# A change to a kernel

A Trainium2 kernel in raw Bass for eight cores. Each change is traced through the code before it is run; then its result is given, and at the end why.

## The inputs

From the reference program:

~~~python
kernel_name = 'mk_recurrent_d1_jaxref_2048_7b313b'
~~~

The reference program's inputs, by name, type and shape, before any split over the cores:

~~~text
L0_attn_x: float32 [2, 4096, 2048]
L0_attn_Wq: float32 [2048, 2048]
L0_attn_bq: float32 [2048]
L0_attn_Wk: float32 [2048, 2048]
L0_attn_bk: float32 [2048]
L0_attn_Wv: float32 [2048, 2048]
L0_attn_bv: float32 [2048]
L0_attn_Wo: float32 [2048, 2048]
L0_attn_bo: float32 [2048]
L0_ffn_SU_ug: float32 [2048]
L0_ffn_SU_dp: float32 [8192]
L0_ffn_Wscale_ug: float32 [16384]
L0_ffn_Wscale_dp: float32 [2048]
L0_ffn_W_up: float32 [8192, 2048]
L0_ffn_W_gate: float32 [8192, 2048]
L0_ffn_W_down: float32 [2048, 8192]
~~~

## The kernel

This version passes the check below. Parts that the changes do not touch are left out, as marked.

~~~python
import math
import numpy as np
import concourse.bass as bass
import concourse.mybir as mybir
from concourse.bass_utils import run_bass_kernel_spmd
F32 = mybir.dt.float32
F16 = mybir.dt.float16
BF16 = mybir.dt.bfloat16
AF = mybir.ActivationFunctionType
ALU = mybir.AluOpType
NEG_BIG = -60000.0
BAND_TH = 100.0
def alibi_slopes(n):
    def pow2_slopes(n):
        start = 2 ** (-(2 ** -(math.log2(n) - 3)))
        return [start * start ** i for i in range(n)]
    if math.log2(n).is_integer():
        return pow2_slopes(n)
    c = 2 ** math.floor(math.log2(n))
    return pow2_slopes(c) + alibi_slopes(2 * c)[::2][: n - c]
class Cfg:
    def __init__(self, S=4096, E=2048, I=8192):
        self.S, self.E, self.I = S, E, I
        self.QG = 256
        self.H = E // 128
        self.FT = E // 128
        self.IT = I // 128
        self.TOKF = S // 4
# ... lines 29 to 31 left out
        self.CS = 32
# ... lines 33 to 41 left out
    def grp(self, j, r):
        return 4 * j + (r if j % 2 == 0 else 3 - r)
def build_mwin(cfg, r):
    cols = []
    for j in range(cfg.NSLOT):
        g0 = cfg.grp(j, r) * cfg.QG
        w = np.arange(cfg.mw_w[j])[None, :]
        p = np.arange(128)[:, None]
        dist = g0 + w - (cfg.caps[j] - 1) * 128 - p
        cols.append(np.where(dist >= 0, -dist, NEG_BIG))
    return np.ascontiguousarray(np.concatenate(cols, axis=1).astype(np.float32))
def build_h128():
    h = np.array([[1.0]], dtype=np.float32)
    for _ in range(7):
        h = np.block([[h, h], [h, -h]])
    return h.astype(np.float32)
class Tick:
    def __init__(self, eng, sem):
        self.eng, self.sem, self.n = eng, sem, 0
    def after(self, ins):
        self.n += 1
        ins.then_inc(self.sem, 1)
        self.eng.wait_ge(self.sem, self.n)
def ln_plan(NSLAB_A, NSLAB_F):
    order = []
    step = NSLAB_A // max(1, NSLAB_F // 2)
    fi = NSLAB_A
    for a in range(NSLAB_A):
        order.append(a)
        if (a + 1) % step == 0 and fi < NSLAB_A + NSLAB_F:
            order += [fi, fi + 1]
            fi += 2
    pos = {s: p for p, s in enumerate(order)}
    n = len(order)
    pre, mid = [], []
    head, tail = 0, 0
    first = [("h", 0), ("h", 1), ("t", 0)]
    head, tail = 2, 1
    for k in range(NSLAB_A):
        steps = []
        while head <= min(n - 1, pos[k] + 2):
            while tail <= head - 2:
                steps.append(("t", tail))
                tail += 1
            steps.append(("h", head))
            head += 1
        pre.append(steps)
        m = []
        while tail < head and (order[tail] >= NSLAB_A or order[tail] <= k + 1):
            m.append(tail)
            tail += 1
        mid.append(m)
    pre[0] = first + [s for s in pre[0]]
    last = [("t", t) for t in range(tail, n)]
    assert head == n
    return order, pos, pre, mid, last
def build_program(cfg):
    S, E, I, QG = cfg.S, cfg.E, cfg.I, cfg.QG
    FT, IT, H = cfg.FT, cfg.IT, cfg.H
    NSLOT, CS = cfg.NSLOT, cfg.CS
    TOKF = cfg.TOKF
    NSLAB_A = S // 128
    NSLAB_F = TOKF // 128
    NSLAB = NSLAB_A + NSLAB_F
    FH = TOKF // 2
    ITQ = IT // 4
    THN = max(1, TOKF // 512)
    TCH = TOKF // THN
    UPC = max(1, TOKF // 512)
    UCH = TOKF // UPC
    nst1 = int(math.log2(FT))
    nst2 = int(math.log2(IT))
    NSL = TOKF // CS
    KT = S // 128
    VCH = E // 512
    QCH = TOKF // 512 if TOKF >= 512 else 1
    QW = min(512, TOKF)
    MWTOT = sum(cfg.mw_w)
    nc = bass.Bass("TRN2", target_bir_lowering=False)
    din = lambda n, sh: nc.dram_tensor(n, sh, F32, kind="ExternalInput").ap()
# ... lines 122 to 132 left out
    mwin_d = din("mwin", [128, MWTOT])
    su_ug_d = din("su_ug", [E])
    su_dp_d = din("su_dp", [I])
    wsc_d = din("wsc", [2 * I])
    wdp_d = din("wdp", [E])
    wupT_d = din("wupT", [E, I])
    wgT_d = din("wgT", [E, I])
    wdT_d = din("wdT", [I, E])
    h128_d = din("h128", [128, 128])
    out_d = nc.dram_tensor("out", [E, TOKF], F32, kind="ExternalOutput").ap()
    k_dram = nc.dram_tensor("k_scr", [H, 128, S], BF16, kind="Internal").ap()
    v_dram = nc.dram_tensor("v_scr", [S, E], BF16, kind="Internal").ap()
    s_dram = nc.dram_tensor("s_scr", [E, TOKF], BF16, kind="Internal").ap()
    BASE0 = ((int(nc.sbuf_base) + 63) // 64) * 64
    def at(name, shape, dt, o):
        return nc.alloc_sbuf_tensor_at(name, shape, dt, offset=BASE0 + o).ap()
    _o = [0]
    def cst(name, shape, dt):
        o = (_o[0] + 63) // 64 * 64
        ap = at(name, shape, dt, o)
        _o[0] = o + int(np.prod(shape[1:])) * mybir.dt.size(dt)
        return ap
    ones1_b = cst("ones1_b", [1, 128], BF16)
    ones128_b = cst("ones128_b", [128, 1], BF16)
    ones1_f = cst("ones1_f", [1, 128], F32)
    h128_b = cst("h128_b", [128, 128], BF16)
    su_ug_l = cst("su_ug_l", [128, FT], F32)
    su_dp_l = cst("su_dp_l", [128, IT], F32)
    upvec = cst("upvec", [128, IT], F32)
    gatevec = cst("gatevec", [128, IT], F32)
    dnvec = cst("dnvec", [128, FT], F32)
    bq_l = cst("bq_l", [128, H], F32)
    bk_l = cst("bk_l", [128, H], F32)
# ... lines 166 to 182 left out
    sz_U4 = ITQ * TOKF * 2
# ... lines 184 to 188 left out
    szD = max(5 * FT * 256,
              E * 4,
              3 * FT * 256 + 2 * TOKF * 4,
              3 * 1024)
    A = R0
    B = A + szA
    Cr = B + szB
    D = Cr + szC
    TOP = D + szD
    LIMIT = 229300 - BASE0 - 1024
# ... lines 199 to 218 left out
    wv_b = at("wv_b", [128, FT * E], BF16, B)
    q_sb = at("q_sb", [128, H * TOKF], BF16, B)
    OT_sb = at("OT_sb", [128, H * NSLOT * QG], BF16, B + H * TOKF * 2)
    Us = [at("U0", [128, ITQ * TOKF], BF16, A),
          at("U1", [128, ITQ * TOKF], BF16, A + sz_U4),
          at("U2", [128, ITQ * TOKF], BF16, B),
          at("U3", [128, ITQ * TOKF], BF16, B + sz_U4)]
    xnTf = at("xnTf", [128, FT * TOKF], BF16, Cr)
    C1 = at("C1", [128, IT * CS], F32, Cr)
    C2 = at("C2", [128, IT * CS], F32, Cr + IT * CS * 4)
    p4c = Cr + 2 * IT * CS * 4
    g_st = at("g_st", [128, 2 * FH], BF16, p4c)
    ss_st = at("ss_st", [128, 2 * FH], BF16, p4c + FH * 4)
    xf_st = at("xf_st", [128, 2 * FH], F32, p4c + FH * 8)
    o_st = at("o_st", [128, 2 * FH], F32, p4c + FH * 16)
# ... lines 234 to 240 left out
    wring = [at(f"wring{i}", [128, FT * 128], BF16, D + i * FT * 256)
             for i in range(3)]
    A_st = at("A_st", [128, TOKF], F32, D + 3 * FT * 256)
    B_st = at("B_st", [128, TOKF], F32, D + 3 * FT * 256 + TOKF * 4)
    K2 = next(k for k in (4, 2, 1)
              if IT % k == 0 and 4 * k * 1024 <= szD)
    NWDR = 5 if 5 * K2 * 1024 <= szD else 4
    wdring = [at(f"wdring{i}", [128, K2 * 512], BF16, D + i * K2 * 1024)
              for i in range(NWDR)]
    assert NWDR * K2 * 1024 <= szD
    def Uap(it, c0, w):
        t = Us[it // ITQ]
        base = (it % ITQ) * TOKF
        return t[:, base + c0: base + c0 + w]
    pb = [nc.alloc_psum_tensor(f"pb{i}", [128, 512], F32).ap() for i in range(8)]
    nc.sbuf_base = BASE0 + ((TOP + 63) // 64) * 64
    blk = nc.Block()
    blk.__enter__()
    S_NAMES = ("c0", "h128", "ones", "wkd", "vec0", "slmm", "slo", "bvmm", "bvB",
               "xt0", "xt1", "sq", "sqmm", "rows", "var", "sd", "rstd", "bc", "bcev", "xnt", "dch",
               "kmm", "kev", "kd0", "kd1", "vmm", "vev", "vd0", "vd1", "wqd", "qmm", "qev", "mwd",
               "kh0", "kh1", "vh0", "vh1", "st", "al", "ex", "pv", "rcp", "rbm", "rbc", "oev",
               "wod", "womm", "woev", "sp0", "sp1", "su", "h1mm", "xhev",
               "wu0", "wu1", "wu2", "ugmm", "ugev", "u", "h2mm", "h2ev", "z",
               "wd0", "wd1", "wd2", "wd3", "wd4", "dnmm", "gs", "ld0", "ld1", "comb", "out0", "out1")
    sem = {n: nc.alloc_semaphore("s_" + n) for n in S_NAMES}
    order, posA, pre, mid, last = ln_plan(NSLAB_A, NSLAB_F)
# ... lines 268 to 273 left out
    NG = g
    head_end = [tasks[(h + 1) * NSLOT - 1][4] + tasks[(h + 1) * NSLOT - 1][3] for h in range(H)]
    mw_base = [sum(cfg.mw_w[:j]) for j in range(NSLOT)]
    PV_LA = 3
    nch = max(1, FH // 512)
    wch = FH // nch
    NX = 2 * FT * nch
    NUG = 2 * IT
    NH2 = IT * UPC
    NLD = IT // K2
    NEOG = FT // 4
    NQ = H * QCH
    NOUT = 2 * FT
    def kd_total(par):
        return 16 * (NSLAB_A // 2)
    def vd_total(par):
        return 16 * NSLAB_A * VCH // 2
    @blk.sync
    def sync_program(sp):
        for dst, src in [
            (su_ug_l, su_ug_d.rearrange("(t p) -> p t", p=128)),
            (su_dp_l, su_dp_d.rearrange("(t p) -> p t", p=128)),
            (upvec, wsc_d[0:I].rearrange("(t p) -> p t", p=128)),
            (gatevec, wsc_d[I:2 * I].rearrange("(t p) -> p t", p=128)),
            (dnvec, wdp_d.rearrange("(t p) -> p t", p=128)),
# ... lines 299 to 303 left out
        ]:
            sp.dma_start(dst[:], src, allow_slow_non_contiguous=True).then_inc(sem["c0"], 16)
        sp.wait_ge(sem["kd0"], kd_total(0))
        sp.wait_ge(sem["kd1"], kd_total(1))
        sp.wait_ge(sem["vd0"], vd_total(0))
        sp.wait_ge(sem["vd1"], vd_total(1))
        sp.wait_ge(sem["mwd"], 16)
        for h in range(H):
            hp = h % 2
            if h >= 2:
                sp.wait_ge(sem["pv"], head_end[h - 2])
            sp.dma_start(kh[hp][:], k_dram[h, :, :]).then_inc(sem["kh%d" % hp], 16)
            sp.dma_start(vh[hp].rearrange("p (t d) -> p t d", t=KT),
                         v_dram[:, h * 128:h * 128 + 128].rearrange("(t p) d -> p t d", p=128),
                         ).then_inc(sem["vh%d" % hp], 16)
        for gc in range(NOUT):
            ps, eo, par = gc // FT, gc % FT, gc % 2
            sp.wait_ge(sem["comb"], gc + 1)
            sp.dma_start(out_d[eo * 128:(eo + 1) * 128, ps * FH:(ps + 1) * FH],
                         res_st[:, par * FH:(par + 1) * FH]).then_inc(sem["out%d" % par], 16)
        sp.wait_ge(sem["out0"], 16 * (NOUT // 2))
        sp.wait_ge(sem["out1"], 16 * (NOUT // 2))
    @blk.gpsimd
    def gpsimd_program(gp):
        gp.dma_start(h128_b[:], h128_d[:]).then_inc(sem["h128"], 16)
        gp.memset(ones1_b[:], 1.0)
        gp.memset(ones128_b[:], 1.0)
        gp.memset(ones1_f[:], 1.0).then_inc(sem["ones"], 1)
        gp.dma_start(wk_b.rearrange("p (t d) -> p t d", t=FT),
                     wkT_d.rearrange("(t p) d -> p t d", p=128)).then_inc(sem["wkd"], 16)
        gp.dma_start(wv_b.rearrange("p (t d) -> p t d", t=FT),
                     wvT_d.rearrange("(t p) d -> p t d", p=128)).then_inc(sem["wkd"], 16)
        gp.wait_ge(sem["bvB"], VCH)
        for p in range(NSLAB):
            slab = order[p]
            src = xfT_d if slab >= NSLAB_A else xT_d
            c = (slab - NSLAB_A if slab >= NSLAB_A else slab) * 128
            if p >= 2:
                gp.wait_ge(sem["xnt"], p - 1)
            gp.dma_start(xTb[p % 2].rearrange("p (t c) -> p t c", t=FT),
                         src[:, c:c + 128].rearrange("(t p) c -> p t c", p=128),
                         ).then_inc(sem["xt%d" % (p % 2)], 16)
        gp.wait_ge(sem["vmm"], NSLAB_A * VCH)
        gp.dma_start(wq_b.rearrange("p (t d) -> p t d", t=FT),
                     wqT_d.rearrange("(t p) d -> p t d", p=128)).then_inc(sem["wqd"], 16)
        gp.wait_ge(sem["qev"], NQ)
        gp.dma_start(mwin_s[:], mwin_d[:]).then_inc(sem["mwd"], 16)
        gp.wait_ge(sem["oev"], H * NSLOT)
        gp.dma_start(wo_b.rearrange("p (t d) -> p t d", t=FT),
                     woT_d.rearrange("(t p) d -> p t d", p=128)).then_inc(sem["wod"], 16)
        gp.wait_ge(sem["womm"], NSLOT * FT)
        for n in range(NUG):
            it, slot = n // 2, n % 3
            wd = wupT_d if n % 2 == 0 else wgT_d
            if n >= 3:
                gp.wait_ge(sem["ugmm"], n - 2)
            gp.dma_start(wring[slot].rearrange("p (t c) -> p t c", t=FT),
                         wd[:, it * 128:it * 128 + 128].rearrange("(t p) c -> p t c", p=128),
                         ).then_inc(sem["wu%d" % slot], 16)
        gp.wait_ge(sem["u"], IT)
        for n in range(2 * NEOG * NLD):
            eog, it4, slot = (n // NLD) % NEOG, n % NLD, n % NWDR
            if n >= NWDR:
                gp.wait_ge(sem["dnmm"], n - NWDR + 1)
            gp.dma_start(wdring[slot].rearrange("p (b c) -> p b c", b=K2),
                         wdT_d[it4 * K2 * 128:(it4 + 1) * K2 * 128, eog * 512:eog * 512 + 512].rearrange(
                             "(b p) c -> p b c", p=128)).then_inc(sem["wd%d" % slot], 16)
    @blk.tensor
    def tensor_program(pe):
        pe.wait_ge(sem["c0"], 160)
        pe.wait_ge(sem["ones"], 1)
        pe.matmul(pb[6][:, 0:H], ones1_f[:], slopes_r[:], start=True, stop=True).then_inc(sem["slmm"], 1)
        for ch in range(VCH):
            if ch >= 1:
                pe.wait_ge(sem["bvB"], ch)
            pe.matmul(pb[7][:, 0:512], ones1_f[:], bv_r[0:1, ch * 512:(ch + 1) * 512],
                      start=True, stop=True).then_inc(sem["bvmm"], 1)
        def ln_head(p):
            par = p % 2
# ... lines 383 to 389 left out
            for ft in range(FT):
                ins = pe.matmul(pb[0][0:1, 128:256], ones128_b[:], sq_scr[:, ft * 128:ft * 128 + 128],
                                start=(ft == 0), stop=(ft == FT - 1))
            ins.then_inc(sem["sqmm"], 1)
        def ln_tail(p):
            par = p % 2
            pe.wait_ge(sem["rstd"], p + 1)
            if p >= 1:
                pe.wait_ge(sem["bcev"], p)
            pe.matmul(pb[1][:, 0:128], ones1_f[:], rstd_row[0:1, par * 128:par * 128 + 128], start=True, stop=True)
            pe.matmul(pb[1][:, 128:256], ones1_f[:], mrstd_row[0:1, par * 128:par * 128 + 128],
                      start=True, stop=True).then_inc(sem["bc"], 1)
        for k in range(NSLAB_A):
            for kind, p in pre[k]:
# ... lines 404 to 410 left out
            for hch in range(H):
# ... lines 412 to 414 left out
                for ft in range(FT):
                    ins = pe.matmul(pb[2 + hch % 2][:, 0:128],
                                    wk_b[:, (ft * H + hch) * 128:(ft * H + hch) * 128 + 128],
                                    xb[:, ft * 128:ft * 128 + 128], start=(ft == 0), stop=(ft == FT - 1))
                ins.then_inc(sem["kmm"], 1)
                if hch == 1:
                    for p in mid[k]:
                        ln_tail(p)
            for vch in range(VCH):
# ... lines 424 to 426 left out
                for ft in range(FT):
                    ins = pe.matmul(pb[4 + vch % 2][:, 0:512], xb[:, ft * 128:ft * 128 + 128],
                                    wv_b[:, ft * E + vch * 512:ft * E + vch * 512 + 512],
                                    start=(ft == 0), stop=(ft == FT - 1))
                ins.then_inc(sem["vmm"], 1)
        for kind, p in last:
            ln_tail(p)
# ... lines 434 to 436 left out
        for k2 in range(NQ):
# ... lines 438 to 440 left out
            for ft in range(FT):
                ins = pe.matmul(pb[2 + k2 % 2][:, 0:QW],
                                wq_b[:, (ft * H + hch) * 128:(ft * H + hch) * 128 + 128],
                                xnTf[:, ft * TOKF + u * QW:ft * TOKF + u * QW + QW],
                                start=(ft == 0), stop=(ft == FT - 1))
            ins.then_inc(sem["qmm"], 1)
        pe.wait_ge(sem["qev"], NQ)
        def pv(hj, idx):
            h, j, cap, W, g0 = tasks[hj]
            par, hp, e4, rho = hj % 2, h % 2, (g0 + idx) % 4, cap - W + idx
            pe.wait_ge(sem["ex"], g0 + idx + 1)
            if idx == 0:
                pe.wait_ge(sem["vh%d" % hp], 16 * (h // 2 + 1))
                if hj >= 2:
                    pe.wait_ge(sem["oev"], hj - 1)
            pe.matmul(pb[4 + par][:, 0:QG], vh[hp][:, rho * 128:rho * 128 + 128], ETs[e4][:],
                      start=(idx == 0), stop=(idx == W - 1))
            pe.matmul(pb[6 + par][0:1, 0:QG], ones128_b[:], ETs[e4][:],
                      start=(idx == 0), stop=(idx == W - 1)).then_inc(sem["pv"], 1)
        def row_bcast(hj):
            par = hj % 2
            pe.wait_ge(sem["rcp"], hj + 1)
            pe.matmul(pb[6 + par][:, 0:QG], ones1_f[:], rinv2[0:1, par * QG:par * QG + QG],
                      start=True, stop=True).then_inc(sem["rbm"], 1)
        for hj in range(H * NSLOT):
            h, j, cap, W, g0 = tasks[hj]
            hp = h % 2
            for idx in range(W):
# ... lines 469 to 474 left out
                pe.matmul(pb[g % 4][:, 0:QG], kh[hp][:, rho * 128:rho * 128 + 128],
                          q_sb[:, h * TOKF + j * QG:h * TOKF + j * QG + QG],
                          start=True, stop=True).then_inc(sem["st"], 1)
                if idx == 2 and hj >= 1:
                    row_bcast(hj - 1)
# ... lines 480 to 486 left out
        for kk in range(NSLOT * FT):
# ... lines 488 to 490 left out
            for ein in range(H):
                ins = pe.matmul(pb[6 + par][:, 0:QG],
                                wo_b[:, (ein * FT + eo) * 128:(ein * FT + eo) * 128 + 128],
                                OT_sb[:, (ein * NSLOT + j) * QG:(ein * NSLOT + j) * QG + QG],
                                start=(ein == 0), stop=(ein == H - 1))
            ins.then_inc(sem["womm"], 1)
        pe.wait_ge(sem["h128"], 16)
        for gk in range(NX):
            hh, k = gk // (FT * nch), gk % (FT * nch)
            if k == 0:
                pe.wait_ge(sem["su"], (hh + 1) * (nst1 + 1))
            if gk >= 2:
                pe.wait_ge(sem["xhev"], gk - 1)
            pe.matmul(pb[gk % 2][:, 0:wch], h128_b[:], F2b[:, k * wch:k * wch + wch],
                      start=True, stop=True).then_inc(sem["h1mm"], 1)
        pe.wait_ge(sem["xhev"], NX)
        for n in range(NUG):
            it, ki, slot = n // 2, n % 2, n % 3
            bk0 = (0 if it % 2 == 0 else 4) + 2 * ki
            pe.wait_ge(sem["wu%d" % slot], 16 * (n // 3 + 1))
            if n >= 4:
                pe.wait_ge(sem["ugev"], n - 3)
            for ft in range(FT):
                for u in range(UPC):
                    ins = pe.matmul(pb[bk0 + u][:, 0:UCH], wring[slot][:, ft * 128:ft * 128 + 128],
                                    xnTf[:, ft * TOKF + u * UCH:ft * TOKF + u * UCH + UCH],
                                    start=(ft == 0), stop=(ft == FT - 1))
            ins.then_inc(sem["ugmm"], 1)
        pe.wait_ge(sem["ugev"], NUG - 2)
        for k in range(NH2):
            it, u = k // UPC, k % UPC
            pe.wait_ge(sem["u"], it + 1)
            if k >= 4:
                pe.wait_ge(sem["h2ev"], k - 3)
            pe.matmul(pb[k % 4][:, 0:UCH], h128_b[:], Uap(it, u * UCH, UCH),
                      start=True, stop=True).then_inc(sem["h2mm"], 1)
        for n in range(2 * NEOG * NLD):
            g2, it4, slot = n // NLD, n % NLD, n % NWDR
            ps = g2 // NEOG
            pe.wait_ge(sem["wd%d" % slot], 16 * (n // NWDR + 1))
            if it4 == 0:
                pe.wait_ge(sem["z"], NSL // 2 if ps == 0 else NSL)
                if g2 >= 2:
                    pe.wait_ge(sem["gs"], 4 * (g2 - 1))
            for iti in range(K2):
                it = it4 * K2 + iti
                for e4 in range(4):
                    ins = pe.matmul(pb[(g2 % 2) * 4 + e4][:, 0:FH],
                                    wdring[slot][:, iti * 512 + e4 * 128:iti * 512 + e4 * 128 + 128],
                                    Uap(it, ps * FH, FH), start=(it == 0), stop=(it == IT - 1))
            ins.then_inc(sem["dnmm"], 1)
    @blk.vector
    def vector_program(dv):
        own = Tick(dv, sem["dch"])
        dv.wait_ge(sem["c0"], 160)
        inv1 = 1.0 / math.sqrt(E)
        own.after(dv.tensor_scalar(upvec[:], upvec[:], inv1, None, ALU.mult))
# ... lines 548 to 567 left out
        def ln_tail(p):
# ... lines 569 to 573 left out
            for ft in range(FT):
# ... lines 575 to 578 left out
                if ft < FT - 1:
                    own.after(ins)
            ins.then_inc(sem["xnt"], 1)
            dv.wait_ge(sem["xnt"], p + 1)
        for k in range(NSLAB_A):
# ... lines 584 to 599 left out
        for kind, p in last:
            ln_tail(p)
        def row_recip(hj):
            par = hj % 2
            h, j, cap, W, g0 = tasks[hj]
            dv.wait_ge(sem["pv"], g0 + W)
            if hj >= 2:
                dv.wait_ge(sem["rbm"], hj - 1)
            dv.reciprocal(rinv2[0:1, par * QG:par * QG + QG], pb[6 + par][0:1, 0:QG]).then_inc(sem["rcp"], 1)
        def row_scale(hj):
            par = hj % 2
            h, j = tasks[hj][0:2]
            dv.wait_ge(sem["rbc"], hj + 1)
            o = (h * NSLOT + j) * QG
            dv.tensor_mul(OT_sb[:, o:o + QG], pb[4 + par][:, 0:QG],
                          rbB2[:, par * QG:par * QG + QG]).then_inc(sem["oev"], 1)
        dv.wait_ge(sem["mwd"], 16)
        dv.wait_ge(sem["slo"], 1)
        for hj in range(H * NSLOT):
            h, j, cap, W, g0 = tasks[hj]
            for idx in range(W):
                g = g0 + idx
                coff = mw_base[j] + (W - 1 - idx) * 128
                dv.wait_ge(sem["st"], g + 1)
                dv.scalar_tensor_tensor(pb[g % 4][:, 0:QG], mwin_s[:, coff:coff + QG], slopes_l[:, h:h + 1],
                                        pb[g % 4][:, 0:QG], ALU.mult, ALU.add).then_inc(sem["al"], 1)
# ... lines 626 to 631 left out
        for hh in range(2):
# ... lines 633 to 635 left out
            for ft in range(FT):
                ins = dv.tensor_scalar(Fbuf[:, ft * FH:(ft + 1) * FH],
                                       xnTf[:, ft * TOKF + hh * FH:ft * TOKF + hh * FH + FH],
                                       su_ug_l[:, ft:ft + 1], None, ALU.mult)
            ins.then_inc(sem["su"], 1)
            src, dst = Fbuf, F2buf
            for st in range(nst1):
# ... lines 643 to 645 left out
                d4 = dd.rearrange("p (g two w) -> p g two w", two=2, w=d * FH)
                dv.wait_ge(sem["su"], hh * (nst1 + 1) + st + 1)
                dv.tensor_add(d4[:, :, 0, :], s4[:, :, 0, :], s4[:, :, 1, :])
                dv.tensor_sub(d4[:, :, 1, :], s4[:, :, 0, :], s4[:, :, 1, :]).then_inc(sem["su"], 1)
                src, dst = dst, src
        for it in range(IT):
            dv.wait_ge(sem["ugev"], 2 * it + 2)
            dv.tensor_mul(Uap(it, 0, TOKF), A_st[:], B_st[:]).then_inc(sem["u"], 1)
        dv.wait_ge(sem["h2ev"], NH2)
        dv.wait_ge(sem["ugmm"], NUG)
        q = ITQ
        for sl in range(NSL):
            sl0 = sl * CS
            if sl:
                dv.wait_ge(sem["z"], sl)
            c3 = C1.rearrange("p (t c) -> p t c", c=CS)
            for half, (ua, ub) in enumerate(((Us[0], Us[2]), (Us[1], Us[3]))):
                a = ua.rearrange("p (t c) -> p t c", c=TOKF)[:, :, sl0:sl0 + CS]
                b = ub.rearrange("p (t c) -> p t c", c=TOKF)[:, :, sl0:sl0 + CS]
                dv.tensor_add(c3[:, half * q:(half + 1) * q, :], a, b)
                ins = dv.tensor_sub(c3[:, 2 * q + half * q:2 * q + (half + 1) * q, :], a, b)
            own.after(ins)
            src, dst = C1, C2
            for st in range(nst2 - 2, -1, -1):
                d = 1 << st
                if st:
                    s4 = src.rearrange("p (g two w) -> p g two w", two=2, w=d * CS)
                    d4 = dst.rearrange("p (g two w) -> p g two w", two=2, w=d * CS)
                    dv.tensor_add(d4[:, :, 0, :], s4[:, :, 0, :], s4[:, :, 1, :])
                    own.after(dv.tensor_sub(d4[:, :, 1, :], s4[:, :, 0, :], s4[:, :, 1, :]))
                    src, dst = dst, src
            s4 = src.rearrange("p (g two w) -> p g two w", two=2, w=CS)
            for uq in range(4):
                utv = Us[uq].rearrange("p (t two c) -> p t two c", two=2, c=TOKF)[:, :, :, sl0:sl0 + CS]
                gg = uq * (ITQ // 2)
                dv.tensor_add(utv[:, :, 0, :], s4[:, gg:gg + ITQ // 2, 0, :], s4[:, gg:gg + ITQ // 2, 1, :])
                ins = dv.tensor_sub(utv[:, :, 1, :], s4[:, gg:gg + ITQ // 2, 0, :], s4[:, gg:gg + ITQ // 2, 1, :])
            ins.then_inc(sem["z"], 1)
        for gc in range(NOUT):
            par = gc % 2
            s = slice(par * FH, (par + 1) * FH)
            dv.wait_ge(sem["gs"], gc + 1)
            dv.wait_ge(sem["ld%d" % par], 32 * (gc // 2 + 1))
            if gc >= 2:
                dv.wait_ge(sem["out%d" % par], 16 * (gc // 2))
            own.after(dv.tensor_mul(o_st[:, s], g_st[:, s], ss_st[:, s]))
            dv.tensor_add(res_st[:, s], o_st[:, s], xf_st[:, s]).then_inc(sem["comb"], 1)
    @blk.scalar
    def scalar_program(ac):
# ... lines 695 to 699 left out
        def ln_head(p):
            par = p % 2
            s = slice(par * 128, par * 128 + 128)
            ac.wait_ge(sem["sqmm"], p + 1)
            if p >= 2:
                ac.wait_ge(sem["rstd"], p - 1)
            ac.activation(m_row[0:1, s], pb[0][0:1, 0:128], AF.Copy, scale=1.0 / E)
            ac.activation(sq_row[0:1, s], pb[0][0:1, 128:256], AF.Copy, scale=1.0 / E).then_inc(sem["rows"], 1)
            ac.wait_ge(sem["var"], p + 1)
            ac.activation(msq_row[0:1, s], var_row[0:1, s], AF.Sqrt).then_inc(sem["sd"], 1)
        def ln_tail(p):
            par = p % 2
            s = slice(par * 128, par * 128 + 128)
            ac.wait_ge(sem["bc"], p + 1)
            if p >= 2:
                ac.wait_ge(sem["xnt"], p - 1)
            ac.copy(rstdB[:, s], pb[1][:, 0:128])
            ac.copy(mrstdB[:, s], pb[1][:, 128:256]).then_inc(sem["bcev"], 1)
# ... lines 718 to 740 left out
        for kind, p in last:
# ... lines 742 to 750 left out
        def row_copy(hj):
            par = hj % 2
            ac.wait_ge(sem["rbm"], hj + 1)
            ac.copy(rbB2[:, par * QG:par * QG + QG], pb[6 + par][:, 0:QG]).then_inc(sem["rbc"], 1)
# ... lines 755 to 765 left out
        for kk in range(NSLOT * FT):
            j, eo, par = kk // FT, kk % FT, kk % 2
            ac.wait_ge(sem["womm"], kk + 1)
            if kk >= 2:
                ac.wait_ge(sem["sp%d" % par], 16 * (kk // 2))
            ac.activation(sstg[par][:], pb[6 + par][:, 0:QG], AF.Identity,
                          bias=bo_l[:, eo:eo + 1]).then_inc(sem["woev"], 1)
            ac.wait_ge(sem["woev"], kk + 1)
            ac.dma_start(s_dram[eo * 128:eo * 128 + 128, j * QG:j * QG + QG],
                         sstg[par][:]).then_inc(sem["sp%d" % par], 16)
        for gk in range(NX):
            hh, k = gk // (FT * nch), gk % (FT * nch)
            ft, chi = k // nch, k % nch
            ac.wait_ge(sem["h1mm"], gk + 1)
            c = ft * TOKF + hh * FH + chi * wch
            ac.activation(xnTf[:, c:c + wch], pb[gk % 2][:, 0:wch], AF.Copy).then_inc(sem["xhev"], 1)
        for n in range(NUG):
            it, ki = n // 2, n % 2
            bk0 = (0 if it % 2 == 0 else 4) + 2 * ki
            vec = upvec if ki == 0 else gatevec
            func = AF.Copy if ki == 0 else AF.Silu
            dstb = A_st if ki == 0 else B_st
            ac.wait_ge(sem["ugmm"], n + 1)
            if it >= 1:
                ac.wait_ge(sem["u"], it)
            for u in range(UPC):
                ins = ac.activation(dstb[:, u * UCH:(u + 1) * UCH], pb[bk0 + u][:, 0:UCH], func,
                                    scale=vec[:, it:it + 1])
            ins.then_inc(sem["ugev"], 1)
        for k in range(NH2):
            it, u = k // UPC, k % UPC
            ac.wait_ge(sem["h2mm"], k + 1)
            ac.activation(Uap(it, u * UCH, UCH), pb[k % 4][:, 0:UCH], AF.Copy).then_inc(sem["h2ev"], 1)
        ac.wait_ge(sem["sp0"], 16 * (NSLOT * FT // 2))
        ac.wait_ge(sem["sp1"], 16 * (NSLOT * FT // 2))
        def last_loads(gc):
            ps, eo, par = gc // FT, gc % FT, gc % 2
            s = slice(par * FH, (par + 1) * FH)
            tk0 = ps * FH
            ac.dma_start(ss_st[:, s], s_dram[eo * 128:(eo + 1) * 128, tk0:tk0 + FH]).then_inc(sem["ld%d" % par], 16)
            ac.dma_start(xf_st[:, s], xfT_d[eo * 128:(eo + 1) * 128, tk0:tk0 + FH]).then_inc(sem["ld%d" % par], 16)
        for gc in range(NOUT):
            ps, eo, par = gc // FT, gc % FT, gc % 2
            ac.wait_ge(sem["dnmm"], (gc // 4 + 1) * NLD)
            if gc >= 2:
                ac.wait_ge(sem["comb"], gc - 1)
            ac.activation(g_st[:, par * FH:(par + 1) * FH], pb[(gc // 4 % 2) * 4 + gc % 4][:, 0:FH], AF.Silu,
                          scale=dnvec[:, eo:eo + 1]).then_inc(sem["gs"], 1)
            last_loads(gc)
    blk.__exit__(None, None, None)
    return nc
def _host_in_maps(cfg, inputs):
    x = np.ascontiguousarray(inputs["x"], dtype=np.float32)
    h128 = build_h128()
    slopes_all = np.asarray(cfg.slopes, np.float32)
    wqT = np.ascontiguousarray(inputs["Wq"].T)
    wkT = np.ascontiguousarray(inputs["Wk"].T)
    wvT = np.ascontiguousarray(inputs["Wv"].T)
    woT = np.ascontiguousarray(inputs["Wo"].T)
    wupT = np.ascontiguousarray(inputs["W_up"].T)
    wgT = np.ascontiguousarray(inputs["W_gate"].T)
    wdT = np.ascontiguousarray(inputs["W_down"].T)
    in_maps = []
    for c in range(8):
        b, r = c // 4, c % 4
        grps = [cfg.grp(j, r) for j in range(cfg.NSLOT)]
        cols = np.concatenate([np.arange(g * cfg.QG, (g + 1) * cfg.QG)
                               for g in grps])
        xb = x[b]
        in_maps.append({
            "xT": np.ascontiguousarray(xb.T),
            "xfT": np.ascontiguousarray(xb.T[:, cols]),
            "wqT": wqT, "wkT": wkT, "wvT": wvT, "woT": woT,
            "bq": np.ascontiguousarray(inputs["bq"]),
            "bk": np.ascontiguousarray(inputs["bk"]),
            "bv": np.ascontiguousarray(inputs["bv"]),
            "bo": np.ascontiguousarray(inputs["bo"]),
            "slopes": slopes_all,
            "mwin": build_mwin(cfg, r),
            "su_ug": np.ascontiguousarray(inputs["su_ug"]),
            "su_dp": np.ascontiguousarray(inputs["su_dp"]),
            "wsc": np.ascontiguousarray(inputs["wsc"]),
            "wdp": np.ascontiguousarray(inputs["wdp"]),
            "wupT": wupT, "wgT": wgT, "wdT": wdT,
            "h128": h128,
        })
    return in_maps
def run(cfg, inputs):
    nc = build_program(cfg)
    in_maps = _host_in_maps(cfg, inputs)
    res = run_bass_kernel_spmd(nc, in_maps, core_ids=list(range(8)))
    out = np.empty((2, cfg.S, cfg.E), np.float32)
    for c in range(8):
        b, r = c // 4, c % 4
        o = np.asarray(res.results[c]["out"])
        for j in range(cfg.NSLOT):
            g = cfg.grp(j, r)
            out[b, g * cfg.QG:(g + 1) * cfg.QG, :] = \
                o[:, j * cfg.QG:(j + 1) * cfg.QG].T
    return out
# ... lines 866 to 869 left out
    cfg = Cfg(S=4096, E=2048, I=8192)
    inputs = dict(
        x=np.asarray(L0_attn_x, np.float32),
        Wq=np.asarray(L0_attn_Wq, np.float32),
        Wk=np.asarray(L0_attn_Wk, np.float32),
        Wv=np.asarray(L0_attn_Wv, np.float32),
        Wo=np.asarray(L0_attn_Wo, np.float32),
# ... lines 877 to 884 left out
        W_up=np.asarray(L0_ffn_W_up, np.float32),
        W_gate=np.asarray(L0_ffn_W_gate, np.float32),
        W_down=np.asarray(L0_ffn_W_down, np.float32),
# ... lines 888 to 890 left out
~~~

## The check

Each version is built for the chip and then run in the instruction-level simulator with its race detector on. The run must end, and the outputs must be finite and agree with the reference within bounds. A version can fail by a data race, a semaphore race, a deadlock, NaN or inf, wrong values, a read of memory that it has not written, or a refusal by the build. The simulator fills memory that was never written with NaN and refuses most reads of bytes that still belong to an earlier tile.

## Change 1, to the kernel above

~~~diff
--- before.py
+++ after.py
@@ -50,6 +50,11 @@
         dist = g0 + w - (cfg.caps[j] - 1) * 128 - p
         cols.append(np.where(dist >= 0, -dist, NEG_BIG))
     return np.ascontiguousarray(np.concatenate(cols, axis=1).astype(np.float32))
+def build_hd(n, copies):
+    h = np.array([[1.0]], dtype=np.float32)
+    while h.shape[0] < n:
+        h = np.block([[h, h], [h, -h]])
+    return np.kron(np.eye(copies, dtype=np.float32), h).astype(np.float32)
 def build_h128():
     h = np.array([[1.0]], dtype=np.float32)
     for _ in range(7):
@@ -110,8 +115,6 @@
     UPC = max(1, TOKF // 512)
     UCH = TOKF // UPC
     nst1 = int(math.log2(FT))
-    nst2 = int(math.log2(IT))
-    NSL = TOKF // CS
     KT = S // 128
     VCH = E // 512
     QCH = TOKF // 512 if TOKF >= 512 else 1
@@ -135,13 +138,15 @@
     su_dp_d = din("su_dp", [I])
     wsc_d = din("wsc", [2 * I])
     wdp_d = din("wdp", [E])
-    wupT_d = din("wupT", [E, I])
-    wgT_d = din("wgT", [E, I])
-    wdT_d = din("wdT", [I, E])
+    wup_d = din("wup", [IT, 128, E])
+    wg_d = din("wg", [IT, 128, E])
+    wd_d = din("wd", [FT, 128, I])
     h128_d = din("h128", [128, 128])
+    h64x2_d = din("h64x2", [128, 128])
     out_d = nc.dram_tensor("out", [E, TOKF], F32, kind="ExternalOutput").ap()
     k_dram = nc.dram_tensor("k_scr", [H, 128, S], BF16, kind="Internal").ap()
     v_dram = nc.dram_tensor("v_scr", [S, E], BF16, kind="Internal").ap()
+    y_dram = nc.dram_tensor("y_scr", [128, IT, TOKF], BF16, kind="Internal").ap()
     s_dram = nc.dram_tensor("s_scr", [E, TOKF], BF16, kind="Internal").ap()
     BASE0 = ((int(nc.sbuf_base) + 63) // 64) * 64
     def at(name, shape, dt, o):
@@ -156,6 +161,7 @@
     ones128_b = cst("ones128_b", [128, 1], BF16)
     ones1_f = cst("ones1_f", [1, 128], F32)
     h128_b = cst("h128_b", [128, 128], BF16)
+    h64x2_b = cst("h64x2_b", [128, 128], BF16)
     su_ug_l = cst("su_ug_l", [128, FT], F32)
     su_dp_l = cst("su_dp_l", [128, IT], F32)
     upvec = cst("upvec", [128, IT], F32)
@@ -219,13 +225,13 @@
     wv_b = at("wv_b", [128, FT * E], BF16, B)
     q_sb = at("q_sb", [128, H * TOKF], BF16, B)
     OT_sb = at("OT_sb", [128, H * NSLOT * QG], BF16, B + H * TOKF * 2)
-    Us = [at("U0", [128, ITQ * TOKF], BF16, A),
-          at("U1", [128, ITQ * TOKF], BF16, A + sz_U4),
-          at("U2", [128, ITQ * TOKF], BF16, B),
-          at("U3", [128, ITQ * TOKF], BF16, B + sz_U4)]
+    ur = [at(f"ur{i}", [128, TOKF], BF16, A + i * TOKF * 2) for i in range(2)]
+    yr = [at(f"yr{i}", [128, TOKF], BF16, A + (2 + i) * TOKF * 2) for i in range(3)]
+    NCH = I // 128
+    zs = [at("z0", [128, NCH // 2 * TOKF], BF16, A), at("z1", [128, NCH // 2 * TOKF], BF16, B)]
     xnTf = at("xnTf", [128, FT * TOKF], BF16, Cr)
-    C1 = at("C1", [128, IT * CS], F32, Cr)
-    C2 = at("C2", [128, IT * CS], F32, Cr + IT * CS * 4)
+    YQ = 4
+    yin = [at(f"yin{i}", [128, YQ * TOKF], BF16, Cr + i * YQ * TOKF * 2) for i in range(4)]
     p4c = Cr + 2 * IT * CS * 4
     g_st = at("g_st", [128, 2 * FH], BF16, p4c)
     ss_st = at("ss_st", [128, 2 * FH], BF16, p4c + FH * 4)
@@ -242,16 +248,13 @@
              for i in range(3)]
     A_st = at("A_st", [128, TOKF], F32, D + 3 * FT * 256)
     B_st = at("B_st", [128, TOKF], F32, D + 3 * FT * 256 + TOKF * 4)
-    K2 = next(k for k in (4, 2, 1)
-              if IT % k == 0 and 4 * k * 1024 <= szD)
-    NWDR = 5 if 5 * K2 * 1024 <= szD else 4
-    wdring = [at(f"wdring{i}", [128, K2 * 512], BF16, D + i * K2 * 1024)
-              for i in range(NWDR)]
-    assert NWDR * K2 * 1024 <= szD
-    def Uap(it, c0, w):
-        t = Us[it // ITQ]
-        base = (it % ITQ) * TOKF
-        return t[:, base + c0: base + c0 + w]
+    WDC = 16
+    NWDR = 5
+    wdring = [at(f"wdring{i}", [128, WDC * 128], BF16, D + i * WDC * 256) for i in range(NWDR)]
+    assert NWDR * WDC * 256 <= szD
+    def zap(c, u):
+        o = (c % (NCH // 2)) * TOKF + u * UCH
+        return zs[c // (NCH // 2)][:, o:o + UCH]
     pb = [nc.alloc_psum_tensor(f"pb{i}", [128, 512], F32).ap() for i in range(8)]
     nc.sbuf_base = BASE0 + ((TOP + 63) // 64) * 64
     blk = nc.Block()
@@ -261,7 +264,8 @@
                "kmm", "kev", "kd0", "kd1", "vmm", "vev", "vd0", "vd1", "wqd", "qmm", "qev", "mwd",
                "kh0", "kh1", "vh0", "vh1", "st", "al", "ex", "pv", "rcp", "rbm", "rbc", "oev",
                "wod", "womm", "woev", "sp0", "sp1", "su", "h1mm", "xhev",
-               "wu0", "wu1", "wu2", "ugmm", "ugev", "u", "h2mm", "h2ev", "z",
+               "wu0", "wu1", "wu2", "ugmm", "ugev", "u", "h2mm", "h2ev",
+               "ys0", "ys1", "ys2", "yl0", "yl1", "yl2", "yl3", "zmm", "zevA", "zevV",
                "wd0", "wd1", "wd2", "wd3", "wd4", "dnmm", "gs", "ld0", "ld1", "comb", "out0", "out1")
     sem = {n: nc.alloc_semaphore("s_" + n) for n in S_NAMES}
     order, posA, pre, mid, last = ln_plan(NSLAB_A, NSLAB_F)
@@ -279,9 +283,15 @@
     wch = FH // nch
     NX = 2 * FT * nch
     NUG = 2 * IT
-    NH2 = IT * UPC
-    NLD = IT // K2
-    NEOG = FT // 4
+    NP = FT * NCH // WDC
+    NPE = NCH // WDC
+    ZLA = 3
+    def wd_piece(n):
+        if n < 2 * NPE:
+            return n % 2, n // 2
+        return n // NPE, n % NPE
+    def wd_index(eo, q):
+        return 2 * q + eo if eo < 2 else eo * NPE + q
     NQ = H * QCH
     NOUT = 2 * FT
     def kd_total(par):
@@ -316,8 +326,20 @@
             sp.dma_start(vh[hp].rearrange("p (t d) -> p t d", t=KT),
                          v_dram[:, h * 128:h * 128 + 128].rearrange("(t p) d -> p t d", p=128),
                          ).then_inc(sem["vh%d" % hp], 16)
+        for it in range(IT):
+            sp.wait_ge(sem["h2ev"], 2 * it + 2)
+            sp.dma_start(y_dram[:, it, :], yr[it % 3][:]).then_inc(sem["ys%d" % (it % 3)], 16)
+        for r in range(3):
+            sp.wait_ge(sem["ys%d" % r], 16 * len(range(r, IT, 3)))
+        sp.wait_ge(sem["ugmm"], NUG)
+        for g in range(NCH // YQ):
+            if g >= 4:
+                sp.wait_ge(sem["zmm"], (g - 3) * YQ * UPC)
+            src = y_dram.rearrange("p i t -> (p i) t")[g * YQ * 128:(g + 1) * YQ * 128, :]
+            sp.dma_start(yin[g % 4].rearrange("p (c t) -> p c t", c=YQ),
+                         src.rearrange("(c r) t -> r c t", r=128)).then_inc(sem["yl%d" % (g % 4)], 16)
         for gc in range(NOUT):
-            ps, eo, par = gc // FT, gc % FT, gc % 2
+            eo, ps, par = gc // 2, gc % 2, gc % 2
             sp.wait_ge(sem["comb"], gc + 1)
             sp.dma_start(out_d[eo * 128:(eo + 1) * 128, ps * FH:(ps + 1) * FH],
                          res_st[:, par * FH:(par + 1) * FH]).then_inc(sem["out%d" % par], 16)
@@ -326,6 +348,7 @@
     @blk.gpsimd
     def gpsimd_program(gp):
         gp.dma_start(h128_b[:], h128_d[:]).then_inc(sem["h128"], 16)
+        gp.dma_start(h64x2_b[:], h64x2_d[:]).then_inc(sem["h128"], 16)
         gp.memset(ones1_b[:], 1.0)
         gp.memset(ones128_b[:], 1.0)
         gp.memset(ones1_f[:], 1.0).then_inc(sem["ones"], 1)
@@ -354,20 +377,18 @@
         gp.wait_ge(sem["womm"], NSLOT * FT)
         for n in range(NUG):
             it, slot = n // 2, n % 3
-            wd = wupT_d if n % 2 == 0 else wgT_d
+            wd = wup_d if n % 2 == 0 else wg_d
             if n >= 3:
                 gp.wait_ge(sem["ugmm"], n - 2)
-            gp.dma_start(wring[slot].rearrange("p (t c) -> p t c", t=FT),
-                         wd[:, it * 128:it * 128 + 128].rearrange("(t p) c -> p t c", p=128),
-                         ).then_inc(sem["wu%d" % slot], 16)
+            gp.dma_start(wring[slot][:], wd[it]).then_inc(sem["wu%d" % slot], 16)
         gp.wait_ge(sem["u"], IT)
-        for n in range(2 * NEOG * NLD):
-            eog, it4, slot = (n // NLD) % NEOG, n % NLD, n % NWDR
+        for n in range(NP):
+            eo, q = wd_piece(n)
+            slot = n % NWDR
             if n >= NWDR:
                 gp.wait_ge(sem["dnmm"], n - NWDR + 1)
-            gp.dma_start(wdring[slot].rearrange("p (b c) -> p b c", b=K2),
-                         wdT_d[it4 * K2 * 128:(it4 + 1) * K2 * 128, eog * 512:eog * 512 + 512].rearrange(
-                             "(b p) c -> p b c", p=128)).then_inc(sem["wd%d" % slot], 16)
+            gp.dma_start(wdring[slot][:], wd_d[eo][:, q * WDC * 128:(q + 1) * WDC * 128],
+                         ).then_inc(sem["wd%d" % slot], 16)
     @blk.tensor
     def tensor_program(pe):
         pe.wait_ge(sem["c0"], 160)
@@ -494,7 +515,7 @@
                                 OT_sb[:, (ein * NSLOT + j) * QG:(ein * NSLOT + j) * QG + QG],
                                 start=(ein == 0), stop=(ein == H - 1))
             ins.then_inc(sem["womm"], 1)
-        pe.wait_ge(sem["h128"], 16)
+        pe.wait_ge(sem["h128"], 32)
         for gk in range(NX):
             hh, k = gk // (FT * nch), gk % (FT * nch)
             if k == 0:
@@ -504,41 +525,65 @@
             pe.matmul(pb[gk % 2][:, 0:wch], h128_b[:], F2b[:, k * wch:k * wch + wch],
                       start=True, stop=True).then_inc(sem["h1mm"], 1)
         pe.wait_ge(sem["xhev"], NX)
+        def first_transform(it):
+            pe.wait_ge(sem["u"], it + 1)
+            if it >= 1:
+                pe.wait_ge(sem["h2ev"], 2 * it)
+            for u in range(UPC):
+                pe.matmul(pb[6 + u][:, 0:UCH], h128_b[:], ur[it % 2][:, u * UCH:(u + 1) * UCH],
+                          start=True, stop=True).then_inc(sem["h2mm"], 1)
         for n in range(NUG):
-            it, ki, slot = n // 2, n % 2, n % 3
-            bk0 = (0 if it % 2 == 0 else 4) + 2 * ki
+            it, slot = n // 2, n % 3
             pe.wait_ge(sem["wu%d" % slot], 16 * (n // 3 + 1))
-            if n >= 4:
-                pe.wait_ge(sem["ugev"], n - 3)
+            if n >= 3:
+                pe.wait_ge(sem["ugev"], n - 2)
             for ft in range(FT):
                 for u in range(UPC):
-                    ins = pe.matmul(pb[bk0 + u][:, 0:UCH], wring[slot][:, ft * 128:ft * 128 + 128],
+                    ins = pe.matmul(pb[2 * slot + u][:, 0:UCH], wring[slot][:, ft * 128:ft * 128 + 128],
                                     xnTf[:, ft * TOKF + u * UCH:ft * TOKF + u * UCH + UCH],
                                     start=(ft == 0), stop=(ft == FT - 1))
             ins.then_inc(sem["ugmm"], 1)
-        pe.wait_ge(sem["ugev"], NUG - 2)
-        for k in range(NH2):
-            it, u = k // UPC, k % UPC
-            pe.wait_ge(sem["u"], it + 1)
-            if k >= 4:
-                pe.wait_ge(sem["h2ev"], k - 3)
-            pe.matmul(pb[k % 4][:, 0:UCH], h128_b[:], Uap(it, u * UCH, UCH),
-                      start=True, stop=True).then_inc(sem["h2mm"], 1)
-        for n in range(2 * NEOG * NLD):
-            g2, it4, slot = n // NLD, n % NLD, n % NWDR
-            ps = g2 // NEOG
-            pe.wait_ge(sem["wd%d" % slot], 16 * (n // NWDR + 1))
-            if it4 == 0:
-                pe.wait_ge(sem["z"], NSL // 2 if ps == 0 else NSL)
-                if g2 >= 2:
-                    pe.wait_ge(sem["gs"], 4 * (g2 - 1))
-            for iti in range(K2):
-                it = it4 * K2 + iti
-                for e4 in range(4):
-                    ins = pe.matmul(pb[(g2 % 2) * 4 + e4][:, 0:FH],
-                                    wdring[slot][:, iti * 512 + e4 * 128:iti * 512 + e4 * 128 + 128],
-                                    Uap(it, ps * FH, FH), start=(it == 0), stop=(it == IT - 1))
-            ins.then_inc(sem["dnmm"], 1)
+            if n % 2 == 0 and it >= 1:
+                first_transform(it - 1)
+        first_transform(IT - 1)
+        def second_transform(c):
+            g = c // YQ
+            if c % YQ == 0:
+                pe.wait_ge(sem["yl%d" % (g % 4)], 16 * (g // 4 + 1))
+            if c == 0:
+                pe.wait_ge(sem["h2ev"], 2 * IT)
+                pe.wait_ge(sem["ugev"], NUG)
+            if c >= 2:
+                pe.wait_ge(sem["zevA"], c - 1)
+                pe.wait_ge(sem["zevV"], c - 1)
+            for u in range(UPC):
+                o = (c % YQ) * TOKF + u * UCH
+                pe.matmul(pb[4 + 2 * (c % 2) + u][:, 0:UCH], h64x2_b[:], yin[g % 4][:, o:o + UCH],
+                          start=True, stop=True).then_inc(sem["zmm"], 1)
+        def down(eo, c, bank):
+            n = wd_index(eo, c // WDC)
+            slot = n % NWDR
+            if c % WDC == 0:
+                pe.wait_ge(sem["wd%d" % slot], 16 * (n // NWDR + 1))
+            w = wdring[slot][:, (c % WDC) * 128:(c % WDC) * 128 + 128]
+            for u in range(UPC):
+                ins = pe.matmul(pb[bank + u][:, 0:UCH], w, zap(c, u), start=(c == 0), stop=(c == NCH - 1))
+            if c % WDC == WDC - 1:
+                ins.then_inc(sem["dnmm"], 1)
+        for c in range(NCH + ZLA):
+            if c < NCH:
+                second_transform(c)
+            if c >= ZLA:
+                pe.wait_ge(sem["zevA"], c - ZLA + 1)
+                pe.wait_ge(sem["zevV"], c - ZLA + 1)
+                down(0, c - ZLA, 0)
+                down(1, c - ZLA, 2)
+        for eo in range(2, FT):
+            bank = 2 * ((eo + 2) % 4)
+            if eo >= 4:
+                pe.wait_ge(sem["gs"], 2 * (eo - 3))
+            for c in range(NCH):
+                down(eo, c, bank)
     @blk.vector
     def vector_program(dv):
         own = Tick(dv, sem["dch"])
@@ -650,37 +695,15 @@
                 src, dst = dst, src
         for it in range(IT):
             dv.wait_ge(sem["ugev"], 2 * it + 2)
-            dv.tensor_mul(Uap(it, 0, TOKF), A_st[:], B_st[:]).then_inc(sem["u"], 1)
-        dv.wait_ge(sem["h2ev"], NH2)
-        dv.wait_ge(sem["ugmm"], NUG)
-        q = ITQ
-        for sl in range(NSL):
-            sl0 = sl * CS
-            if sl:
-                dv.wait_ge(sem["z"], sl)
-            c3 = C1.rearrange("p (t c) -> p t c", c=CS)
-            for half, (ua, ub) in enumerate(((Us[0], Us[2]), (Us[1], Us[3]))):
-                a = ua.rearrange("p (t c) -> p t c", c=TOKF)[:, :, sl0:sl0 + CS]
-                b = ub.rearrange("p (t c) -> p t c", c=TOKF)[:, :, sl0:sl0 + CS]
-                dv.tensor_add(c3[:, half * q:(half + 1) * q, :], a, b)
-                ins = dv.tensor_sub(c3[:, 2 * q + half * q:2 * q + (half + 1) * q, :], a, b)
-            own.after(ins)
-            src, dst = C1, C2
-            for st in range(nst2 - 2, -1, -1):
-                d = 1 << st
-                if st:
-                    s4 = src.rearrange("p (g two w) -> p g two w", two=2, w=d * CS)
-                    d4 = dst.rearrange("p (g two w) -> p g two w", two=2, w=d * CS)
-                    dv.tensor_add(d4[:, :, 0, :], s4[:, :, 0, :], s4[:, :, 1, :])
-                    own.after(dv.tensor_sub(d4[:, :, 1, :], s4[:, :, 0, :], s4[:, :, 1, :]))
-                    src, dst = dst, src
-            s4 = src.rearrange("p (g two w) -> p g two w", two=2, w=CS)
-            for uq in range(4):
-                utv = Us[uq].rearrange("p (t two c) -> p t two c", two=2, c=TOKF)[:, :, :, sl0:sl0 + CS]
-                gg = uq * (ITQ // 2)
-                dv.tensor_add(utv[:, :, 0, :], s4[:, gg:gg + ITQ // 2, 0, :], s4[:, gg:gg + ITQ // 2, 1, :])
-                ins = dv.tensor_sub(utv[:, :, 1, :], s4[:, gg:gg + ITQ // 2, 0, :], s4[:, gg:gg + ITQ // 2, 1, :])
-            ins.then_inc(sem["z"], 1)
+            if it >= 2:
+                dv.wait_ge(sem["h2mm"], 2 * (it - 1))
+            dv.tensor_mul(ur[it % 2][:], A_st[:], B_st[:]).then_inc(sem["u"], 1)
+        dv.wait_ge(sem["ys0"], 16 * len(range(0, IT, 3)))
+        dv.wait_ge(sem["ys1"], 16 * len(range(1, IT, 3)))
+        dv.wait_ge(sem["ys2"], 16 * len(range(2, IT, 3)))
+        for c in range(NCH):
+            dv.wait_ge(sem["zmm"], 2 * c + 2)
+            dv.tensor_copy(zap(c, 1), pb[4 + 2 * (c % 2) + 1][:, 0:UCH]).then_inc(sem["zevV"], 1)
         for gc in range(NOUT):
             par = gc % 2
             s = slice(par * FH, (par + 1) * FH)
@@ -779,9 +802,15 @@
             ac.wait_ge(sem["h1mm"], gk + 1)
             c = ft * TOKF + hh * FH + chi * wch
             ac.activation(xnTf[:, c:c + wch], pb[gk % 2][:, 0:wch], AF.Copy).then_inc(sem["xhev"], 1)
+        def first_out(it):
+            if it >= 3:
+                ac.wait_ge(sem["ys%d" % (it % 3)], 16 * (it // 3))
+            for u in range(UPC):
+                ac.wait_ge(sem["h2mm"], 2 * it + u + 1)
+                ac.activation(yr[it % 3][:, u * UCH:(u + 1) * UCH], pb[6 + u][:, 0:UCH],
+                              AF.Copy).then_inc(sem["h2ev"], 1)
         for n in range(NUG):
             it, ki = n // 2, n % 2
-            bk0 = (0 if it % 2 == 0 else 4) + 2 * ki
             vec = upvec if ki == 0 else gatevec
             func = AF.Copy if ki == 0 else AF.Silu
             dstb = A_st if ki == 0 else B_st
@@ -789,29 +818,36 @@
             if it >= 1:
                 ac.wait_ge(sem["u"], it)
             for u in range(UPC):
-                ins = ac.activation(dstb[:, u * UCH:(u + 1) * UCH], pb[bk0 + u][:, 0:UCH], func,
+                ins = ac.activation(dstb[:, u * UCH:(u + 1) * UCH], pb[2 * (n % 3) + u][:, 0:UCH], func,
                                     scale=vec[:, it:it + 1])
             ins.then_inc(sem["ugev"], 1)
-        for k in range(NH2):
-            it, u = k // UPC, k % UPC
-            ac.wait_ge(sem["h2mm"], k + 1)
-            ac.activation(Uap(it, u * UCH, UCH), pb[k % 4][:, 0:UCH], AF.Copy).then_inc(sem["h2ev"], 1)
+            if ki == 0 and it >= 1:
+                first_out(it - 1)
+        first_out(IT - 1)
+        ac.wait_ge(sem["ys0"], 16 * len(range(0, IT, 3)))
+        ac.wait_ge(sem["ys1"], 16 * len(range(1, IT, 3)))
+        ac.wait_ge(sem["ys2"], 16 * len(range(2, IT, 3)))
+        for c in range(NCH):
+            ac.wait_ge(sem["zmm"], 2 * c + 1)
+            ac.activation(zap(c, 0), pb[4 + 2 * (c % 2)][:, 0:UCH], AF.Copy).then_inc(sem["zevA"], 1)
         ac.wait_ge(sem["sp0"], 16 * (NSLOT * FT // 2))
         ac.wait_ge(sem["sp1"], 16 * (NSLOT * FT // 2))
+        ac.wait_ge(sem["zmm"], NCH * UPC)
         def last_loads(gc):
-            ps, eo, par = gc // FT, gc % FT, gc % 2
+            eo, ps, par = gc // 2, gc % 2, gc % 2
             s = slice(par * FH, (par + 1) * FH)
             tk0 = ps * FH
             ac.dma_start(ss_st[:, s], s_dram[eo * 128:(eo + 1) * 128, tk0:tk0 + FH]).then_inc(sem["ld%d" % par], 16)
             ac.dma_start(xf_st[:, s], xfT_d[eo * 128:(eo + 1) * 128, tk0:tk0 + FH]).then_inc(sem["ld%d" % par], 16)
         for gc in range(NOUT):
-            ps, eo, par = gc // FT, gc % FT, gc % 2
-            ac.wait_ge(sem["dnmm"], (gc // 4 + 1) * NLD)
+            eo, ps, par = gc // 2, gc % 2, gc % 2
+            bank = (2 * eo if eo < 2 else 2 * ((eo + 2) % 4)) + ps
             if gc >= 2:
                 ac.wait_ge(sem["comb"], gc - 1)
-            ac.activation(g_st[:, par * FH:(par + 1) * FH], pb[(gc // 4 % 2) * 4 + gc % 4][:, 0:FH], AF.Silu,
+            last_loads(gc)
+            ac.wait_ge(sem["dnmm"], wd_index(eo, NPE - 1) + 1)
+            ac.activation(g_st[:, par * FH:(par + 1) * FH], pb[bank][:, 0:FH], AF.Silu,
                           scale=dnvec[:, eo:eo + 1]).then_inc(sem["gs"], 1)
-            last_loads(gc)
     blk.__exit__(None, None, None)
     return nc
 def _host_in_maps(cfg, inputs):
@@ -822,9 +858,12 @@
     wkT = np.ascontiguousarray(inputs["Wk"].T)
     wvT = np.ascontiguousarray(inputs["Wv"].T)
     woT = np.ascontiguousarray(inputs["Wo"].T)
-    wupT = np.ascontiguousarray(inputs["W_up"].T)
-    wgT = np.ascontiguousarray(inputs["W_gate"].T)
-    wdT = np.ascontiguousarray(inputs["W_down"].T)
+    tiles = lambda w: np.ascontiguousarray(
+        w.reshape(cfg.IT, 128, cfg.FT, 128).transpose(0, 3, 2, 1)).reshape(cfg.IT, 128, cfg.E)
+    wup, wg = tiles(inputs["W_up"]), tiles(inputs["W_gate"])
+    wd = np.ascontiguousarray(inputs["W_down"].reshape(cfg.FT, 128, cfg.IT, cfg.I // 128, 2).transpose(
+        0, 4, 2, 3, 1)).reshape(cfg.FT, 128, cfg.I)
+    h64x2 = build_hd(64, 2)
     in_maps = []
     for c in range(8):
         b, r = c // 4, c % 4
@@ -846,8 +885,8 @@
             "su_dp": np.ascontiguousarray(inputs["su_dp"]),
             "wsc": np.ascontiguousarray(inputs["wsc"]),
             "wdp": np.ascontiguousarray(inputs["wdp"]),
-            "wupT": wupT, "wgT": wgT, "wdT": wdT,
-            "h128": h128,
+            "wup": wup, "wg": wg, "wd": wd,
+            "h128": h128, "h64x2": h64x2,
         })
     return in_maps
 def run(cfg, inputs):
~~~

### Trace

1. The diff, in order.
   - `build_hd`: a host matrix. `nst2` and `NSL` go.
   - Weight inputs become `wup`, `wg` [64,128,2048] and `wd` [16,128,8192]. `h64x2` and the DRAM scratch `y_scr` are added.
   - `Us`, `C1`, `C2` give way to `ur` (2), `yr` (3), `zs` (2) and `yin` (4). `wdring` becomes 5 slots of 16 blocks.
   - New semaphores: `ys0..2`, `yl0..3`, `zmm`, `zevA`, `zevV`. `z` goes.
   - sync: stores of `yr`, loads of `yin`, a new output order.
   - gpsimd: an `h64x2` load, contiguous weight loads, 64 down pieces.
   - PE: up/gate banks 0 to 5, first transform in banks 6 and 7, second transform in 4 to 7, down banks by `eo`.
   - DVE: a product into `ur`, copies of half of z. ACT: `first_out`, the other half of z, a new tail.
   - Host: weight layouts.

2. Numbers: FT=16, IT=64, NCH=64, TOKF=1024, FH=UCH=512, UPC=2, WDC=16, NPE=4, NP=64, NOUT=32.

3. Do the indices agree? `y_dram` as `(p i) t` has row p*64+i. Chunk c holds p=2c and 2c+1, each with all 64 values of i. `build_hd(64, 2)` is a block diagonal of two H64, so output row b*64+it is feature it*128+2c+b. The host splits W_down's columns as (it, c, b) and transposes to [eo, b, it, c, ei], so partition b*64+it, column c*128+ei. These agree. `tiles` gives partition ei and column ft*128+ii, which is what the `wring[slot][:, ft * 128:...]` slice reads.

4. Do the buffers fit? `ur` and `yr` take A to A+10240, inside the old U0. z0 and z1 are 65536 bytes each, as two old U tiles were. `yin` is 4*8192=32768 bytes, exactly `xnTf`. `wdring` is 5*4096=20480, and `szD` is at least 5*16*256=20480. The space closes.

5. `g_st`, `ss_st`, `xf_st` and `o_st` start at Cr+16384, inside yin2 and yin3. Can a tail load land on live `yin`? ACT runs `ac.wait_ge(sem["zmm"], NCH * UPC)` (128) before its first `last_loads`; `zmm`=128 means that every second-transform matmul has read its input. Closed.

6. First stage by hand. PE runs n=0, 1, 2, then `first_transform(0)`, which waits for u>=1; u needs ugev=2, from ACT n=0 and 1. ACT then does n=2 and `first_out(0)`, which waits for h2mm 1 and 2. No cycle. Up/gate n=3 reuses banks 0 and 1 after ugev>=1, the evacuation of n=0. `first_transform(it)` waits for h2ev>=2*it before rewriting banks 6 and 7. DVE at it=2 rewrites `ur[0]` after h2mm>=2. The last trip, it=63, is called after the loop on both engines. Closed.

7. `yr`: ACT at it=3 waits for ys0>=16, the end of store 0. Stores per slot are 22, 21, 21; sync, ACT and DVE wait for those totals before loading `yin` or writing z over `yr`. Store it is issued only after h2ev>=2*it+2, so one DMA at a time counts on each `ys`. The skill page on DMA says that only the full 16 means landed, and each wait asks for full multiples. Closed.

8. `yin`: group 0 waits for ugmm=128, so `xnTf` is no longer read. Group 4 waits for zmm>=8, the end of group 0; group 15 waits for 96, the end of group 11. PE waits for yl at 16*(g//4+1). Closed.

9. Second transform: chunk c writes banks 4,5 (even) or 6,7 (odd), and from c=2 waits for zevA and zevV>=c-1, both evacuations of chunk c-2. At c=0 it waits for h2ev=128 and ugev=128, so no earlier bank is still being read. `down(0, c-3, 0)` waits for both zev counts>=c-2. Closed.

10. Down pieces: n=0..7 alternate eo 0 and 1, then n=eo*4+q. PE raises dnmm in that order: q=0 gives 1 and 2, q=3 gives 7 and 8, eo=2 gives 9 to 12. Loader n=5 waits for dnmm>=1, n=8 for dnmm>=4. `wd_index` inverts `wd_piece`. Closed, and none of these waits involves ACT.

11. Down banks. eo=0 accumulates in banks 0,1 and eo=1 in banks 2,3. Then `bank = 2 * ((eo + 2) % 4)` gives eo=2: 2*(4%4)=0; eo=3: 2; eo=4: 4; eo=5: 6; eo=6: 0. So eo=2 goes into banks 0,1 again. Has ACT emptied them by then? The only bank wait is `if eo >= 4:` followed by `pe.wait_ge(sem["gs"], 2 * (eo - 3))`. Neither eo=2 nor eo=3 has a wait on `gs`.

12. Could another wait stand in for it? The first `down(2, 0, 0)` waits only for wd3>=32, the load of n=8, which follows dnmm>=4. Its z operands were ready earlier. ACT reads banks 0 and 1 for gc=0 and 1 only after `ac.wait_ge(sem["dnmm"], wd_index(eo, NPE - 1) + 1)`, which is dnmm>=7. PE raises 7 and 8 two matmuls apart and then issues a start=True matmul into bank 0. Nothing orders that write after ACT's Silu read of pb[0]. eo=3 against the reads of banks 2 and 3 is the same.

13. Later trips: eo=6 in banks 0,1 waits for gs>=6, so eo=2 is out. eo=4 takes banks 4,5, emptied by the zev waits. eo=15 takes bank 2, last used by eo=11, and waits for gs>=24. Only eo=2 and eo=3 are open.

14. The PSUM skill page calls a TensorE write and a ScalarE read of one bank and quadrant at the same time a collision, and says that the hardware does not arbitrate. Here the pair has no semaphore edge on any schedule.

15. Tail: `last_loads(gc)` waits for comb>=gc-1, so each half is free again and each `ld` counts one pair of loads at a time. The `sp` waits stay. No deadlock appears, since PE never waits too much.

16. Weighing: layout, space, rings and counts close. The remaining fault is the rewriting of banks 0 to 3 by eo=2 and eo=3 without a wait on `gs`, unordered with ACT's reads. Overwritten sums would also give wrong values, but the race at the access itself comes first. The forecast is a data race on a PSUM bank.

Verdict before the run: it fails with a data race (chance of passing: 4 in 100).

### Result

The version failed with a data race.

~~~text
PsumBankConflict: PSUM bank conflict (core 0): Activation READ(pb0) and the earlier PE WRITE(pb0) both use PSUM bank 0, partitions 0-31, and nothing orders them: the earlier instruction is PE instruction #20903 and engine Activation is only synchronized with PE instructions through #20900.
Prior Instruction I-25775 :  PE Matmult out=[dt.float32@pb0_set:[[512, 128], [1, 512]]] in=[dt.bfloat16@z0_99_set:[[32768, 128], [1, 512]], dt.bfloat16@wdring3_125_set:[[2048, 128], [1, 128]]] start_tensor_calc=True stop_tensor_calc=False tile_size=(128, 128) tile_position=(0, 0) 
Current Instruction I-40437 : ACT Activation out=[dt.bfloat16@g_st_106_set:[[1024, 128], [1, 512]]] in=[dt.float32@pb0_set:[[512, 128], [1, 512]], 0, dt.float32@dnvec_52_set:[[16, 128], [1, 1]], 0] func=ActivationFunctionType.Silu  update:S[s_gs]++1
~~~

## Trying a fix

Steps 11 and 12 found this fault. PE #20903 is eo=2's start=True matmul, with `wdring3` for n=8, into `pb0`; ACT's Silu reads bank 0 for gc=0, synchronized only through #20900. Trips eo=2 and eo=3 need gs>=2 and gs>=4.

~~~diff
--- before.py
+++ after.py
@@ -581,6 +581,5 @@
         for eo in range(2, FT):
             bank = 2 * ((eo + 2) % 4)
-            if eo >= 4:
-                pe.wait_ge(sem["gs"], 2 * (eo - 3))
+            pe.wait_ge(sem["gs"], 2 * (eo - 1 if eo < 4 else eo - 3))
             for c in range(NCH):
                 down(eo, c, bank)
~~~

For eo=2 the wait is gs>=2, after the reads of banks 0 and 1; for eo=3 it is gs>=4, after banks 2 and 3. Later counts stay. The new risk is a deadlock, but gc=0 to 3 need only dnmm 7 and 8, which PE raises first, and their combines need nothing from eo=2. A fault hidden in the tail or in left-out placements remains possible but unlikely. Chance of passing: 93 in 100.

The patched version passed the check.

The run confirms that `gs`>=2 and `gs`>=4 suffice and that no deadlock follows; the patched version was not run on a chip. This is a cure. It gives up an overlap: PE cannot start eo=2 or eo=3 while ACT empties the banks that each reuses. For eo=4 and eo=5 the wait adds nothing to the `gs`>=4 already waited for. The two `bank` lines are another place to mend: banks 4 to 7 are free when eo=2 starts.

## Why change 1 failed

The deciding rule, from the Trainium skill's PSUM page, is that two engines on one bank and quadrant need an order between them, reads and writes alike. In the replaced code `pe.wait_ge(sem["gs"], 4 * (g2 - 1))` supplied it from `g2` = 2 on, the first trip that reuses a set of four banks.

A chip would be exposed too: that page reports wrong data and error 1004, and eo=0's sums could be overwritten before being read (not run).

The trace in hindsight. Steps 11 and 12 decided it, and "two matmuls apart" in step 12 agrees with the message. Recounted: `wd3`>=32 for n=8, `dnmm` 7 and 8, `gs`>=6 at eo=6 and 24 at eo=15, `zmm` 96 for group 15, and the 10240, 65536 and 32768 bytes. The pass of the patched version bears out, for the simulator, steps 3 to 10 and 15, since those lines stayed. The eo=3 pair on banks 2 and 3 is not shown by the message, and no run tested its wait alone.

To carry over. When a change rotates accumulation groups through PSUM banks and its reuse wait starts at a given trip, list bank by trip and check that every trip before it takes a bank whose last reader was already waited for.
